# A change to a kernel

A Trainium2 kernel in raw Bass. Each change is traced through the code before it is run; then its result is given, and at the end why.

## The inputs

From the reference program:

~~~python
kernel_name = 'mk_conv_seq_d1_conv_nhwc512_08b3f2'
_drawn_inputs = setup_inputs
def setup_inputs(seed: int = 0):
    np.random.seed(seed)
    _w = jnp.asarray
    def _rec_inputs():
        import jax
        import jax.numpy as jnp
        _gk = jax.random.key(seed)
        x = 7.22e-05 + 1 * jax.random.normal(jax.random.fold_in(_gk, 1), (16, 32, 32, 512), jnp.float32)
        return x
    x = _rec_inputs()
    def _L0_conv_setup():
        import jax, jax.numpy as jnp
        import numpy as np
        CH = 512
        HEADS = 8
        HEAD_CH = 64
        HIDDEN = HEADS * HEAD_CH
        GROUPS = 32
        EPS = 1e-05
        def group_norm(x, scale, offset):
            b, h, w, c = x.shape
            xg = x.reshape(b, h, w, GROUPS, c // GROUPS)
            mean = jnp.mean(xg, axis=(1, 2, 4), keepdims=True)
            var = jnp.var(xg, axis=(1, 2, 4), keepdims=True)
            xg = (xg - mean) * jax.lax.rsqrt(var + EPS)
            return xg.reshape(b, h, w, c) * scale + offset
        key = jax.random.key(seed)
        ks = jax.random.split(key, 6)
        x = jax.random.normal(ks[0], (16, 32, 32, CH), dtype=jnp.float32)
        gn_scale = jnp.ones((CH,), dtype=jnp.float32)
        gn_offset = jnp.zeros((CH,), dtype=jnp.float32)
        w_qkv = jax.random.normal(ks[1], (CH, 3 * HIDDEN), dtype=jnp.float32) * 0.02
        w_out = jax.random.normal(ks[2], (HIDDEN, CH), dtype=jnp.float32) * 0.02
        b_out = jax.random.normal(ks[3], (CH,), dtype=jnp.float32) * 0.02
        return {'x': x, 'gn_scale': gn_scale, 'gn_offset': gn_offset, 'w_qkv': w_qkv, 'w_out': w_out, 'b_out': b_out}
    _L0_conv_all = _L0_conv_setup()
    _L0_conv_in = {k: v for k, v in _L0_conv_all.items() if k in ('gn_scale', 'gn_offset', 'w_qkv', 'w_out', 'b_out', )}
    del _L0_conv_all
    return {
        "x": x,
        "L0_conv_gn_scale": _L0_conv_in["gn_scale"],
        "L0_conv_gn_offset": _L0_conv_in["gn_offset"],
        "L0_conv_w_qkv": _L0_conv_in["w_qkv"],
        "L0_conv_w_out": _L0_conv_in["w_out"],
        "L0_conv_b_out": _L0_conv_in["b_out"],
    }
def setup_inputs(seed=0):
    import zlib
    import numpy as np
    out = dict(_drawn_inputs(seed))
    spreads = {'L0_conv_gn_scale': (1.0, 0.6), 'L0_conv_gn_offset': (0.0, 0.742)}
    factors = {'L0_conv_b_out': 3.014}
    for name, (base, spread) in spreads.items():
        noise = np.random.default_rng([zlib.crc32(name.encode()), seed]).standard_normal(out[name].shape)
        drawn = base * np.exp(spread * noise) if base else spread * noise
        out[name] = jnp.asarray(drawn.astype(out[name].dtype))
    for name, factor in factors.items():
        out[name] = (out[name] * factor).astype(out[name].dtype)
    return out
~~~

## The kernel

This version passes the check below. Parts that the changes do not touch are left out, as marked.

~~~python
import numpy as np
import concourse.bass as bass
from concourse import mybir
from contextlib import ExitStack
F32, F16, I32 = mybir.dt.float32, mybir.dt.float16, mybir.dt.int32
ACT = mybir.ActivationFunctionType
ALU = mybir.AluOpType
AX = mybir.AxisListType
P = 128
B, TOK, CH = 16, 1024, 512
HEADS, HD = 8, 64
GROUP = 16
EPS = 1e-5
CC = CH // P
TB = TOK // P
HALF = 512
VW = 130
LO = HD + 1
PV_COLS = 3 * (LO + HD) + LO
UNITS = 64
TOP = 2.0 ** 14
ROWC = 2.0 ** 15
PLACED = 3 * 16
SHIFT_UP = 8 * float(np.log(2.0))
EXPONENT = 0x7F800000
RSQRT_GUESS = float(0x5F3759DF)
NEWTON = 3
PIECES = 2 * CC
NORMED_MAX = float(GROUP * TOK) ** 0.5
Q_SCALE, K_SCALE, V_SCALE = 3, 4, 5
Q_HI, Q_LO, K_HI, K_LO = range(4)
DVE_STEPS = 7
TOP_LEAD = 6
def head_slot(pair, hh):
    return (pair % 2) * 2 + hh
def rows_of(hh):
    return slice(hh * HD, hh * HD + HD)
def v_slot(head):
    return head + 4 if head < 4 else head - 4
def unit_max(step, u, last=False):
    head, qb = divmod(16 * step + u + TOP_LEAD, TB)
    return [] if last and head == HEADS else [("max", head // 2 % 4, head % 2, qb)]
def unit_shift(step, u, last=False):
    return [("shift", pair, hh, qb // 4) for _, pair, hh, qb in unit_max(step, u, last) if qb % 4 == 3]
def unit_stats(step, u, last=False):
    kind = {(0, 15): "mean", (1, 3): "var"}.get((step, u))
    return [(kind,)] if kind and not last else []
def shift_before(step, u, last=False):
    if u > 0:
        return unit_shift(step, u - 1, last) + unit_stats(step, u - 1, last)
    return unit_shift(step - 1, 15, last) + unit_stats(step - 1, 15, last) if step > 0 else []
JOBS = [["qk"] * 4 + ["out"] * 4, ["qk"] * 4 + ["out"] * 4, ["qk"] * 4 + ["v"] * 4, ["qk"] * 4 + ["v"] * 4]
def unit_job(step, u, first=False, last=False):
    j = u // 2
    kind = JOBS[step][j]
    if kind == "qk":
        return [] if last and step == 3 else [("qk", (step + 1) % 4, "qk"[j % 2], j // 2)]
    if kind == "out":
        return [] if first else [("out", j - 4 + 4 * step)]
    return [] if last else [("v", j - 4 + 4 * (step - 2))]
def job_before(step, u, first=False, last=False):
    return unit_job(step, u - 1, first, last) if u % 2 == 0 and u > 0 else []
TURNS = {(0, 1): ("xt", 0), (0, 3): ("xt", 1), (0, 4): ("ot", 3), (0, 7): ("xt", 2), (0, 9): ("xt", 3),
         (2, 0): ("ot", 0), (2, 8): ("ot", 1), (3, 4): ("ot", 2)}
def unit_turn(step, u, first=False, last=False):
    use = TURNS.get((step, u))
    if use is None or (last and use[0] == "xt") or (first and step == 0 and use[0] == "ot"):
        return []
    return [use]
def ring_of(first=False, last=False):
    ring = []
    for v in range(UNITS):
        ring += [("score", v)] + unit_turn(v // 16, v % 16, first, last)
    return ring
BN_AT = {(0, 5): (0, 2), (0, 7): (4, 6), (0, 11): (1, 3), (0, 13): (5, 7)}
AGGREGATE_AT, NEWTON_AT, COEF_AT = (0, 14), (1, 5), (1, 7)
Z_AT = [(1, 8), (1, 10), (1, 13), (1, 15), (2, 2), (2, 5), (2, 7), (2, 10)]
TANH_AT = [(1, 9), (1, 11), (1, 14), (2, 0), (2, 3), (2, 6), (2, 8), (2, 11)]
SILU_FROM = (1, 10)
BIAS_AT = {(3, 0): 0, (3, 2): 1, (3, 5): 2, (3, 6): 3}
LATE_BIAS_AT = {(1, 0): 4, (1, 2): 5, (1, 6): 6, (1, 8): 7}
def silu_ops(step, u):
    n = 16 * step + u - 16 * SILU_FROM[0] - SILU_FROM[1]
    first = 3 * (n // 2) + 2 * (n % 2)
    return [divmod(k, 4) for k in range(first, first + 2 - n % 2) if 0 <= k < 4 * PIECES]
def image_of_tops(b, step, u):
    return b + (16 * step + u + TOP_LEAD) // (8 * HEADS)
def image_of(use, b, step):
    if use[0] in ("xt", "v") or (use[0] == "qk" and step == 3):
        return b + 1
    if use[0] == "out" or (use[0] == "ot" and step == 0):
        return b - 1
    return b
JOBS_PROLOGUE = [("qk", 0, "qk"[i % 2], i // 2) for i in range(4)] + [("v", t) for t in range(TB)]
PROLOGUE = ([("mean",), ("var",)] + JOBS_PROLOGUE[:4]
            + [use for t in range(TB) for use in [("v", t)] + ([("shift", 0, 0, 0)] if t == 6 else [])
               + ([("max", 0, 0, t - 2)] if t >= 2 else [])])
TOPS = ("max", "shift", "mean", "var")
IMAGE_JOBS = [x for s in range(4) for u in range(0, 16, 2) for x in unit_job(s, u)]
HI_PARTS = ("qk", "v")
class Count:
    PER_IMAGE = {"side": len(IMAGE_JOBS), "hi": sum(x[0] in HI_PARTS for x in IMAGE_JOBS),
                 "top": HEADS * (TB + 2) + 2, "shifts": 2 * HEADS}
    def __init__(self, side=0, hi=0, top=0, shifts=0, ring=0, mark=None, shifted=(0, 0)):
        self.side, self.hi, self.top, self.shifts, self.ring = side, hi, top, shifts, ring
        self.shifted = list(shifted)
        self.mark = dict(mark or {"qk": 0, "v": 0})
    def passed(self, use):
        if use[0] in TOPS:
            self.top = self.top + 1
            if use[0] == "shift":
                self.shifts = self.shifts + 1
                self.shifted[use[3]] = self.top
            return
        self.side = self.side + 1
        self.hi = self.hi + (use[0] in HI_PARTS)
        if use[0] in self.mark:
            self.mark[use[0]] = self.side
    def next_slot(self):
        slot = self.ring % 2
        self.ring = self.ring + 1
        return slot
# ... lines 123 to 128 left out
def wait(eng, sem, count):
    if not isinstance(count, int) or count > 0:
        eng.wait_ge(sem, count)
def conv_attention(nc, x, gamma, beta, w_qkv, w_out, b_out, out):
    x_blocks = x.rearrange("b h w c -> (b h w) c").rearrange("(n p) c -> n p c", p=P)
    out_blocks = out.rearrange("b h w c -> (b h w) c").rearrange("(n p) c -> n p c", p=P)
    ctx = ExitStack()
    with ctx:
        def sb(name, shape, dt):
            return ctx.enter_context(nc.sbuf_tensor(name, shape, dt))
        def ps(name, shape, dt):
            return ctx.enter_context(nc.psum_tensor(name, shape, dt))
        def sem(name):
            return ctx.enter_context(nc.semaphore(name))
# ... lines 143 to 147 left out
        bias = sb("bias", [P, CH], F32)
        wq = sb("wq", [P, 2, CC, 3 * CH], F16)
        wo = sb("wo", [P, 2, CC, CH], F16)
        red = sb("red", [P, 8], F32)
        red_w = sb("red_w", [P, CC], F32)
        top = sb("top", [P, 8], F32)
# ... lines 154 to 157 left out
        cns = sb("cns", [P, 4], F32)
# ... lines 159 to 162 left out
        X = sb("X", [P, 2, CC, TOK], F32)
# ... lines 164 to 174 left out
        QK = sb("QK", [P, 4, TOK], F16)
        QK1 = sb("QK1", [P, 4, 2, TOK], F16)
        QK2 = sb("QK2", [P, 4, 2, TOK], F16)
        V = sb("V", [P, TB, 12, VW], F16)
# ... lines 179 to 182 left out
        Pl = sb("Pl", [P, 4, 2 * HALF], F16)
        pv_sum = sb("pv_sum", [P, 2, 4, LO + HD], F32)
        den = sb("den", [P, 2, 4], F32)
        O32 = sb("O32", [P, 2, TB, P], F32)
        OT = sb("OT", [P, 2, CC, TOK], F16)
        res = sb("res", [P, 4, CH], F32)
        w_stage = V[:, :, :, :].rearrange("p t h c -> p (t h c)")[:, 0:2 * CC * 3 * CH].bitcast(F32).rearrange(
            "p (c n) -> p c n", c=CC)
        wo_stage = P32[:, :, :].rearrange("p a b -> p (a b)").rearrange("p (c n) -> p c n", c=CC)
        w_abs = X[:, 1, :, :].rearrange("p c n -> p (c n)").bitcast(F16)[:, 0:CC * 3 * CH].rearrange(
            "p (c n) -> p c n", c=CC)
        x_first = [x_in[:], z[:], th[:], Ph[:, 0:2, :].rearrange("p a n -> p (a n)").bitcast(F32).rearrange(
            "p (t c) -> p t c", t=2)]
        ST = ps("ST", [P, 2, 2 * HALF], F32)
        PV = ps("PV", [P, 512], F32)
        SD = ps("SD", [P, 512], F32)
        TP = ps("TP", [P, 2 * HALF], F32)
# ... lines 200 to 216 left out
        xt_filled = sem("xt_filled")
        xt_out = sem("xt_out")
        ot_filled = sem("ot_filled")
        ot_hi = sem("ot_hi")
        ot_lo = sem("ot_lo")
        res_loaded = [sem(f"res_loaded{i}") for i in range(4)]
        res_biased = sem("res_biased")
        stored = [sem(f"stored{i}") for i in range(4)]
        side_filled = sem("side_filled")
        placed = [sem(f"placed{i}") for i in range(2)]
        side_hi = sem("side_hi")
        side_drained = sem("side_drained")
        top_filled = sem("top_filled")
        top_drained = sem("top_drained")
# ... lines 231 to 251 left out
        o_normed = sem("o_normed")
        def wait_placed(eng, pairs):
            for hh in range(2):
                wait(eng, placed[hh], PLACED * pairs)
        def prologue_bank(cnt):
            return PV[:] if cnt.side % 2 else SD[:]
        block = ctx.enter_context(nc.Block())
        @block.sync
        def _(sp):
            for i in range(TB // 2):
                src = x_blocks[2 * i:2 * i + 2].rearrange("o p c -> p o c")
                sp.dma_start(x_first[i], src).then_inc(x_loaded[i], 16)
                if i == 0:
                    for dst, values in ((gam, gamma), (bet, beta)):
                        sp.dma_start(dst[:], values.rearrange("(c p) -> p c", p=P), allow_slow_non_contiguous=True
                                     ).then_inc(gn_loaded, 16)
            for c in range(CC):
                sp.dma_start(w_stage[:, c], w_qkv[bass.ts(c, P)]).then_inc(w_loaded[c], 16)
            sp.dma_start(wo_stage, w_out.rearrange("(c p) n -> p c n", p=P)).then_inc(wo_loaded, 16)
            sp.dma_start(bias[:], b_out.rearrange("(o c) -> o c", o=1).to_broadcast([P, CH])
                         ).then_inc(bias_loaded, 16)
            def load_x(image, i):
                src = x_blocks[bass.ds(sp.snap(image * TB + 2 * i), 2)].rearrange("o p c -> p o c")
                wait(sp, xt_filled, 4 * image + i)
                sp.dma_start(x_in[:], src).then_inc(x_loaded[i], 16)
            def load_res(image, t):
                src = x_blocks[bass.ds(sp.snap(image * TB + t), 1)].rearrange("o p c -> p (o c)")
                wait(sp, stored[t % 4], 32 * image + 16 * (t // 4))
                sp.dma_start(res[:, t % 4, :], src).then_inc(res_loaded[t % 4], 16)
            def store(image, t, drained):
                dst = out_blocks[bass.ds(sp.snap(image * TB + t), 1)].rearrange("o p c -> p (o c)")
                wait(sp, side_drained, drained)
                sp.dma_start(dst, res[:, t % 4, :]).then_inc(stored[t % 4], 16)
            def place(pair, cnt):
                sp.wait_ge(side_drained, cnt.mark["qk"])
                for hh in range(2):
                    r, other, slot = rows_of(hh), rows_of(1 - hh), head_slot(pair, hh)
                    for dst, src in ((QK1[r, slot], QK[r, Q_HI:4:K_HI - Q_HI]),
                                     (QK1[other, slot], QK[r, Q_HI:4:K_LO - Q_HI]),
                                     (QK2[r, slot], QK[r, Q_LO:K_HI + 1])):
                        sp.dma_start(dst, src).then_inc(placed[hh], 16)
            def move_v(b):
                sp.wait_ge(pv_done, UNITS * b + 1)
                sp.dma_start(V[:, :, 0:4, :], V[:, :, 8:12, :]).then_inc(v_moved, 16)
            def step(b, s, cnt, first=False, last=False):
                for u in range(16):
                    if u % 2 == 0:
                        for use in unit_job(s, u, first, last):
                            cnt.passed(use)
                    if s == 0 and not last:
                        if u == 0 and first:
                            load_x(b + 1, 0)
                        if u in (1, 3, 7):
                            load_x(b + 1, (1, 3, 7).index(u) + 1)
                    if s == 0 and u == 4:
                        move_v(b)
                    if s == 1 and u == 0 and not first:
                        load_res(b - 1, 7)
                    if s == 2 and u == 4:
                        for t in range(4):
                            load_res(b, t)
                    if u == 7 and not (last and s == 3):
                        place((s + 1) % 4, cnt)
                    if s == 3 and u == 14 and not isinstance(b, int):
                        load_x(b + 2, 0)
                    if u % 2 == 1:
                        for use in unit_job(s, u, first, last):
                            if use[0] == "out":
                                store(b - 1, use[1], cnt.side)
                                if 1 <= use[1] <= 3:
                                    load_res(b - 1, use[1] + 3)
# ... lines 323 to 339 left out
            now = cnt.later(B - 2)
            step(B - 2, 2, now)
            step(B - 2, 3, now)
            for s in range(4):
                step(B - 1, s, now, last=True)
            for t in range(TB):
                now.passed(("out", t))
                store(B - 1, t, now.side)
                if t < 4:
                    load_res(B - 1, t + 4)
            for t in range(4):
                sp.wait_ge(stored[t], 32 * B)
        @block.gpsimd
        def _(pool):
            nc.gpsimd.memset(ident32[:], 0.0).then_inc(const_ready, 1)
            nc.gpsimd.memset(group_mean[:], 1.0 / GROUP).then_inc(const_ready, 1)
            pool.wait_ge(const_ready, 2)
            nc.gpsimd.affine_select(out=ident32[:], in_=ident32[:], compare_op=ALU.not_equal, fill=1.0, base=0,
                                    pattern=[[-1, P]], channel_multiplier=1).then_inc(const_ready, 1)
            grouped = group_mean[:].rearrange("p (g c) -> p g c", c=GROUP)
            nc.gpsimd.affine_select(out=grouped, in_=grouped, compare_op=ALU.is_ge, fill=0.0, base=0,
                                    pattern=[[-GROUP, P // GROUP], [0, GROUP]], channel_multiplier=1
                                    ).then_inc(const_ready, 1)
            pool.wait_ge(const_ready, 4)
            nc.gpsimd.affine_select(out=grouped, in_=grouped, compare_op=ALU.is_ge, fill=0.0, base=GROUP - 1,
                                    pattern=[[GROUP, P // GROUP], [0, GROUP]], channel_multiplier=-1
# ... lines 366 to 370 left out
            def newton(image):
                n = 4 * NEWTON * image
                pool.wait_ge(guess_ready, image + 1)
                for i in range(0, 4 * NEWTON, 4):
                    nc.gpsimd.tensor_tensor(nt[:, 0, :], root, root, ALU.mult).then_inc(newton_step, 1)
                    pool.wait_ge(newton_step, n + i + 1)
                    nc.gpsimd.tensor_tensor(nt[:, 1, :], nt[:, 0, :], half_v, ALU.mult).then_inc(newton_step, 1)
                    pool.wait_ge(newton_step, n + i + 2)
                    nc.gpsimd.tensor_tensor(nt[:, 0, :], three_halves, nt[:, 1, :], ALU.subtract
                                            ).then_inc(newton_step, 1)
                    pool.wait_ge(newton_step, n + i + 3)
                    nc.gpsimd.tensor_tensor(root, root, nt[:, 0, :], ALU.mult).then_inc(newton_step, 1)
                    pool.wait_ge(newton_step, n + i + 4)
# ... lines 384 to 388 left out
            def silu(image, par, i, op):
                c, half = i % CC, i // CC
                n = 3 * PIECES * (image - 1) + 3 * i
                if op == 0:
                    pool.wait_ge(silu_ready, PIECES * image + i + 1)
                    nc.gpsimd.tensor_tensor(th[:, i % 2], z[:, i % 2], th[:, i % 2], ALU.mult).then_inc(silu_step, 1)
                if op == 1:
                    pool.wait_ge(silu_step, n + 1)
                    nc.gpsimd.tensor_tensor(xn[:, par, c, half, 0], z[:, i % 2], th[:, i % 2], ALU.add
                                            ).then_inc(silu_step, 1)
                if op == 2:
                    pool.wait_ge(silu_step, n + 2)
                    nc.gpsimd.tensor_tensor(z[:, i % 2], z[:, i % 2], th[:, i % 2], ALU.add).then_inc(silu_step, 1)
                if op == 3:
                    pool.wait_ge(silu_step, n + 3)
                    nc.gpsimd.tensor_tensor(xn[:, par, c, half, 1], z[:, i % 2], xn[:, par, c, half, 0],
                                            ALU.subtract).then_inc(xn_lo, 1)
            def add_bias(image, t):
                pool.wait_ge(res_loaded[t % 4], 32 * image + 16 * (t // 4) + 16)
                nc.gpsimd.tensor_tensor(res[:, t % 4, :], res[:, t % 4, :], bias[:], ALU.add
                                        ).then_inc(res_biased, 1)
            def low_probs(b, v):
                pool.wait_ge(exp_done, UNITS * b + v + 1)
                wait(pool, pv_done, UNITS * b + v - 3)
                nc.gpsimd.tensor_tensor(Pl[:, v % 4, HALF:], P32[:, v % 2, HALF:], Ph[:, v % 4, HALF:], ALU.subtract
                                        ).then_inc(lo_pool, 1)
            def normalise(b, half):
                pool.wait_ge(den_ready, 16 * b + half + 1)
                pair, hh, q = half // 4 % 4, half // 2 % 2, half % 2
                if hh == q == 0:
                    wait(pool, ot_filled, 4 * b + half // 4 - 1)
                nc.gpsimd.tensor_tensor(O32[:, pair % 2, 4 * q:4 * q + 4, rows_of(hh)],
                                        pv_sum[:, half % 2, :, 0:HD],
                                        den[:, half % 2, :].unsqueeze(2).to_broadcast([P, 4, HD]), ALU.mult
                                        ).then_inc(o_normed, 1)
            def step(b, s, par, first=False, last=False):
                for u in range(16):
                    v = 16 * s + u
                    if not (first and v == 0):
                        low_probs(b, v - 1)
                    if v % 4 == 3 and not (first and v == 3):
                        normalise(b, v // 4 - 1)
                    if (s, u) == NEWTON_AT and not last:
                        newton(b + 1)
                    for i, op in [] if last else silu_ops(s, u):
                        silu(b + 1, 1 - par, i, op)
                    if (s, u) in BIAS_AT:
                        add_bias(b, BIAS_AT[s, u])
                    if (s, u) in LATE_BIAS_AT and not first:
                        add_bias(b - 1, LATE_BIAS_AT[s, u])
            newton(0)
            for i in range(PIECES):
                low_xn(0, 0, i)
            pool.wait_ge(bias_loaded, 16)
            step(0, 0, 0, first=True)
            step(0, 1, 0, first=True)
# ... lines 445 to 454 left out
            step(B - 2, 2, 0)
            step(B - 2, 3, 0)
            for s in range(4):
                step(B - 1, s, 1, last=True)
            low_probs(B - 1, UNITS - 1)
            normalise(B - 1, 15)
            for t in range(4, 8):
                add_bias(B - 1, t)
        @block.scalar
        def _(act):
            def side(use, image, cnt, bank=SD[:]):
                if use[0] in HI_PARTS:
                    act.wait_ge(side_filled, cnt.side + 1)
                if use[0] == "qk":
                    _, pair, which, half = use
                    wait_placed(act, 4 * image + pair)
                    hi, col = (Q_HI, Q_SCALE) if which == "q" else (K_HI, K_SCALE)
                    nc.scalar.activation(QK[:, hi, bass.ts(half, HALF)], bank, ACT.Identity,
                                         scale=sc[:, col:col + 1]).then_inc(side_hi, 1)
                if use[0] == "v":
                    wait(act, v_moved, 16 * image)
                    nc.scalar.activation(V[:, use[1], 4:12, 0:HD],
                                         bank.rearrange("p (h d) -> p h d", d=HD), ACT.Identity,
                                         scale=sc[:, V_SCALE:V_SCALE + 1]).then_inc(side_hi, 1)
                cnt.passed(use)
# ... lines 480 to 514 left out
            def step(b, s, par, cnt, first=False, last=False):
                for u in range(16):
                    v = 16 * s + u
                    if v % 4 == 2 and not (first and v == 2):
                        sums_out(b, v // 4 - 1)
                    for use in job_before(s, u, first, last):
                        side(use, image_of(use, b, s), cnt)
                    exponentials(b, v, cnt)
                    for use in unit_turn(s, u, first, last):
                        turned(use, image_of(use, b, s), 1 - par, cnt)
                    if (s, u) in TANH_AT and not last:
                        silu_tanh(b + 1, 1 - par, TANH_AT.index((s, u)))
                    if (s, u) in Z_AT and not last:
                        silu_z(b + 1, 1 - par, Z_AT.index((s, u)))
                for use in unit_job(s, 15, first, last):
                    side(use, image_of(use, b, s), cnt)
# ... lines 531 to 569 left out
        def _(dve):
            steps = [0]
            def then(ins):
                steps[0] += 1
                ins.then_inc(setup_step, 1)
                dve.wait_ge(setup_step, steps[0])
# ... lines 576 to 582 left out
            def side(use, image, cnt, bank=SD[:]):
                kind = use[0]
                dve.wait_ge(side_filled, cnt.side + 1)
                if kind in HI_PARTS:
                    dve.wait_ge(side_hi, cnt.hi + 1)
                if kind == "qk":
                    _, pair, which, half = use
                    cols = bass.ts(half, HALF)
                    wait_placed(dve, 4 * image + pair)
                    hi, lo, col = (Q_HI, Q_LO, Q_SCALE) if which == "q" else (K_HI, K_LO, K_SCALE)
                    nc.vector.scalar_tensor_tensor(out=QK[:, lo, cols], in0=bank, scalar=sc[:, col:col + 1],
                                                   in1=QK[:, hi, cols], op0=ALU.mult,
                                                   op1=ALU.subtract).then_inc(side_drained, 1)
                if kind == "v":
                    wait(dve, v_moved, 16 * image)
                    nc.vector.scalar_tensor_tensor(
                        out=V[:, use[1], 4:12, LO:LO + HD], in0=bank.rearrange("p (h d) -> p h d", d=HD),
                        scalar=sc[:, V_SCALE:V_SCALE + 1], in1=V[:, use[1], 4:12, 0:HD],
                        op0=ALU.mult, op1=ALU.subtract).then_inc(side_drained, 1)
                if kind == "out":
                    dve.wait_ge(res_biased, TB * image + use[1] + 1)
                    nc.vector.scalar_tensor_tensor(out=res[:, use[1] % 4, :], in0=SD[:],
                                                   scalar=cns[:, 1:2], in1=res[:, use[1] % 4, :],
                                                   op0=ALU.mult, op1=ALU.add).then_inc(side_drained, 1)
                cnt.passed(use)
            def low_output(pair, image, slot):
                dve.wait_ge(ot_filled, 4 * image + pair + 1)
                dve.wait_ge(ot_hi, 4 * image + pair + 1)
                nc.vector.tensor_tensor(OT[:, 1, pair, :], ST[:, slot], OT[:, 0, pair, :], ALU.subtract
                                        ).then_inc(ot_lo, 1)
            def shifts(hh, half, cnt):
                blocks = slice(4 * half, 4 * half + 4)
                dve.wait_ge(top_drained, cnt.top)
                nc.vector.tensor_scalar(ms[:, hh, blocks], mx[:, hh, blocks], cns[:, 3:4], -1.0 / (HD * ROWC),
                                        ALU.subtract, ALU.mult).then_inc(shift_ready, 1)
            def top_use(use, image, cnt):
                dve.wait_ge(top_filled, cnt.top + 1)
                if use[0] == "mean":
                    n = DVE_STEPS * image
                    nc.vector.tensor_copy(gmean, TP[:, 0:CC]).then_inc(top_drained, 1)
                    dve.wait_ge(top_drained, cnt.top + 1)
                    nc.vector.tensor_tensor(dev, mv[:, :, 0], gmean, ALU.subtract).then_inc(dve_step, 1)
                    dve.wait_ge(dve_step, n + 1)
                    nc.vector.tensor_tensor(dev2, dev, dev, ALU.mult).then_inc(dve_step, 1)
                    dve.wait_ge(dve_step, n + 2)
                    nc.vector.tensor_tensor(vd, dev2, mv[:, :, 1], ALU.add).then_inc(dev_ready, 1)
                elif use[0] == "var":
                    n = DVE_STEPS * image + 2
                    nc.vector.tensor_scalar(veps, TP[:, 0:CC], EPS, None, ALU.add
                                            ).then_inc(top_drained, 1)
                    dve.wait_ge(top_drained, cnt.top + 1)
                    nc.vector.tensor_scalar(half_v, veps, 0.5, None, ALU.mult)
                    nc.vector.tensor_scalar(half_bits.bitcast(I32), veps.bitcast(I32), 1, None,
                                            ALU.logical_shift_right).then_inc(dve_step, 1)
                    dve.wait_ge(dve_step, n + 1)
                    nc.vector.tensor_scalar(root.bitcast(I32), half_bits.bitcast(I32), -1.0, RSQRT_GUESS,
                                            ALU.mult, ALU.add).then_inc(guess_ready, 1)
                elif use[0] == "max":
                    _, pair, hh, qb = use
                    nc.vector.reduce_max(mx[:, hh, qb:qb + 1], TP[:], AX.X).then_inc(top_drained, 1)
                else:
                    _, pair, hh, half = use
                    r = rows_of(1 - hh)
                    nc.vector.tensor_copy(QK2[r, head_slot(pair, hh), 0, bass.ts(half, HALF)], TP[r, 0:HALF]
                                          ).then_inc(top_drained, 1)
                cnt.passed(use)
                if use[0] == "max" and use[3] in (3, 7):
                    shifts(use[2], use[3] // 4, cnt)
# ... lines 651 to 656 left out
            def aggregate(image):
                for c in range(CC):
                    aggr = nc.vector.bn_aggr(mv[:, c, :], st[:, c, :])
                aggr.then_inc(chan_stats, 1)
                dve.wait_ge(chan_stats, image + 1)
            def coefficients(image):
                n = DVE_STEPS * image + 3
                dve.wait_ge(newton_step, 4 * NEWTON * (image + 1))
                nc.vector.tensor_tensor(a_c, gam[:], root, ALU.mult).then_inc(dve_step, 1)
                dve.wait_ge(dve_step, n + 1)
                nc.vector.tensor_tensor(ma_c, gmean, a_c, ALU.mult).then_inc(dve_step, 1)
                dve.wait_ge(dve_step, n + 2)
                nc.vector.tensor_tensor(b_c, bet[:], ma_c, ALU.subtract).then_inc(dve_step, 1)
                dve.wait_ge(dve_step, n + 3)
                nc.vector.tensor_scalar(ah, a_c, 0.5, None, ALU.mult)
                nc.vector.tensor_scalar(bh, b_c, 0.5, None, ALU.mult).then_inc(dve_step, 1)
                dve.wait_ge(dve_step, n + 4)
                nc.vector.tensor_scalar(az, ah, sc[:, 2:3], None, ALU.mult)
                nc.vector.tensor_scalar(bz, bh, sc[:, 2:3], None, ALU.mult).then_inc(coef_ready, 1)
            def silu(image, par, i):
                c, half = i % CC, i // CC
                dve.wait_ge(silu_ready, PIECES * image + i + 1)
                nc.vector.scalar_tensor_tensor(out=z[:, i % 2], in0=th[:, i % 2], scalar=1.0, in1=z[:, i % 2],
                                               op0=ALU.add, op1=ALU.mult).then_inc(xn_f32, 1)
                dve.wait_ge(xn_f32, PIECES * image + i + 1)
                nc.vector.tensor_copy(xn[:, par, c, half, 0], z[:, i % 2]).then_inc(xn_hi, 1)
            def low_probs(b, v):
                dve.wait_ge(exp_done, UNITS * b + v + 1)
                wait(dve, pv_done, UNITS * b + v - 3)
                nc.vector.tensor_tensor(Pl[:, v % 4, 0:HALF], P32[:, v % 2, 0:HALF], Ph[:, v % 4, 0:HALF],
                                        ALU.subtract).then_inc(lo_dve, 1)
            def sums(b, half):
                dve.wait_ge(pv_out, 16 * b + half + 1)
                nc.vector.reciprocal(den[:, half % 2, :], pv_sum[:, half % 2, :, HD])
                nc.vector.tensor_tensor(pv_sum[:, half % 2, 0:3, 0:HD], pv_sum[:, half % 2, 0:3, 0:HD],
                                        pv_sum[:, half % 2, 0:3, LO:LO + HD], ALU.add).then_inc(den_ready, 1)
            def step(b, s, par, cnt, first=False, last=False):
                turned = []
                for u in range(16):
                    v = 16 * s + u
                    if (s, u) == AGGREGATE_AT and not last:
                        dve.wait_ge(bn_done, b + 2)
                    for use in (shift_before(s, u, last) if not (first and v == 0) else []):
                        top_use(use, b + 1, cnt)
                    for use in job_before(s, u, first, last):
                        side(use, image_of(use, b, s), cnt)
                    for use, slot in turned:
                        low_output(use[1], image_of(use, b, s), slot)
                    if not (first and v == 0):
                        low_probs(b, v - 1)
                    if v % 4 == 3 and not (first and v == 3):
                        sums(b, v // 4 - 1)
                    for use in unit_max(s, u, last):
                        top_use(use, b + 1, cnt)
                    cnt.next_slot()
                    turned = [(use, cnt.next_slot()) for use in unit_turn(s, u, first, last)]
                    turned = [(use, slot) for use, slot in turned if use[0] == "ot"]
                    if not last:
                        if (s, u) in BN_AT:
                            for i in BN_AT[s, u]:
                                channel_stats(b + 1, 1 - par, i)
                        if (s, u) == AGGREGATE_AT:
                            aggregate(b + 1)
                        if (s, u) == COEF_AT:
                            coefficients(b + 1)
                for use in unit_job(s, 15, first, last):
                    side(use, image_of(use, b, s), cnt)
            nc.vector.memset(QK2[:, :, 1, :], ROWC)
            nc.vector.memset(three_halves, 1.5)
            dve.wait_ge(const_ready, 5)
            nc.vector.tensor_copy(ident16[:], ident32[:])
            dve.wait_ge(gn_loaded, 32)
# ... lines 729 to 735 left out
            def w_maximum(c):
                dve.wait_ge(w_loaded[c], 16)
                then(nc.vector.tensor_reduce(red_w[:, c:c + 1], w_stage[:, c], AX.X, ALU.max,
                                             apply_absolute_value=True))
# ... lines 740 to 824 left out
            for s in range(4):
                step(B - 1, s, 1, now, last=True)
            low_probs(B - 1, UNITS - 1)
            sums(B - 1, 15)
            low_output(3, B - 1, now.next_slot())
            for t in range(TB):
                side(("out", t), B - 1, now)
        @block.tensor
        def _(pe):
            PASSES = [(c, i, j) for c in range(CC) for i, j in ((0, 0), (0, 1), (1, 0))]
            def three_passes(bank, stationary, moving, part):
                for c, i, j in PASSES if part is None else PASSES[:6] if part == 0 else PASSES[6:]:
                    ins = nc.tensor.matmul(bank, stationary(i, c), moving(j, c),
                                           start=(c == 0 and i + j == 0), stop=(c == CC - 1 and i == 1))
                return ins
            def top_use(use, image, cnt):
                wait(pe, top_drained, cnt.top)
                if use[0] == "max":
                    _, pair, hh, qb = use
                    slot = head_slot(pair, hh)
                    if qb == 0:
                        pe.wait_ge(placed[hh], PLACED * (4 * image + pair + 1))
                    for kh in range(2):
                        ins = nc.tensor.matmul(TP[:, bass.ts(kh, HALF)], QK1[:, slot, 0, bass.ts(qb, P)],
                                               QK1[:, slot, 1, bass.ts(kh, HALF)], start=True, stop=True)
                if use[0] == "shift":
                    _, pair, hh, half = use
                    pe.wait_ge(shift_ready, cnt.shifts + 1)
                    for i in range(4):
                        qb = 4 * half + i
                        ins = nc.tensor.matmul(TP[:, bass.ts(i, P)], ms[:, hh, qb:qb + 1].to_broadcast([P, P]),
                                               ident16[:], start=True, stop=True)
                if use[0] == "mean":
                    pe.wait_ge(chan_stats, image + 1)
                    ins = nc.tensor.matmul(TP[:, 0:CC], group_mean[:], mv[:, :, 0], start=True, stop=True)
                if use[0] == "var":
                    pe.wait_ge(dev_ready, image + 1)
                    ins = nc.tensor.matmul(TP[:, 0:CC], group_mean[:], vd, start=True, stop=True)
                ins.then_inc(top_filled, 1)
                cnt.passed(use)
            def side(use, image, par, cnt, part=None, bank=SD[:], banks=1):
                kind = use[0]
                if part != 1:
                    wait(pe, side_drained, cnt.side + 1 - banks)
                if kind in ("qk", "v") and part != 1:
                    half = use[3] if kind == "qk" else use[1] // 4
                    pe.wait_ge(xn_lo, PIECES * image + CC * (half + 1))
                if kind == "qk":
                    _, pair, which, half = use
                    col = pair * P + (0 if which == "q" else CH)
                    ins = three_passes(bank, lambda i, c: wq[:, i, c, col:col + P],
                                       lambda j, c: xn[:, par, c, half, j], part)
                if kind == "v":
                    half, block = divmod(use[1], TB // 2)
                    ins = three_passes(bank, lambda i, c: xn[:, par, c, half, i, bass.ts(block, P)],
                                       lambda j, c: wq[:, j, c, 2 * CH:3 * CH], part)
                if kind == "out":
                    if part != 1:
                        pe.wait_ge(ot_lo, 4 * image + 4)
                    ins = three_passes(bank, lambda i, c: OT[:, i, c, bass.ts(use[1], P)],
                                       lambda j, c: wo[:, j, c, :], part)
                if part == 0:
                    return
                ins.then_inc(side_filled, 1)
                cnt.passed(use)
            def turn(use, image, slot, blocks):
                if use[0] == "xt":
                    pe.wait_ge(x_loaded[use[1]], 16 * (image + 1))
                    for t in range(2):
                        for c in range(CC):
                            ins = nc.tensor.transpose(ST[:, slot, bass.ts(2 * c + t, P)],
                                                      blocks[:, t, bass.ts(c, P)], ident32[:])
                    ins.then_inc(xt_filled, 1)
                else:
                    pe.wait_ge(o_normed, 16 * image + 4 * (use[1] + 1))
                    for t in range(TB):
                        ins = nc.tensor.transpose(ST[:, slot, bass.ts(t, P)], O32[:, use[1] % 2, t, :], ident32[:])
                    ins.then_inc(ot_filled, 1)
            def wait_ring(entry, b, first, last):
                ring = ring_of(first, last)
# ... lines 905 to 927 left out
            def times_v(b, v, cnt):
                head, kp = v // 8, v % 4
                pe.wait_ge(exp_done, UNITS * b + v + 1)
                if kp == 0:
                    wait(pe, pv_out, 16 * b + v // 4)
                if v == 0:
                    pe.wait_ge(side_drained, cnt.mark["v"])
                if v == 32:
                    pe.wait_ge(v_moved, 16 * (b + 1))
                for i in range(2):
                    pe.wait_ge(lo_pool if i else lo_dve, UNITS * b + v + 1)
                    kb = 2 * kp + i
                    for qb in range(4):
                        at, to = i * HALF + qb * P, qb * (LO + HD)
                        v_all = V[:, kb, v_slot(head), :]
                        probs_hi, probs_lo = Ph[:, v % 4, at:at + P], Pl[:, v % 4, at:at + P]
                        products = [(slice(to, to + LO + HD), probs_hi, v_all[:, 0:LO + HD])]
                        if qb == 3:
                            products = [(slice(to, to + LO), probs_hi, v_all[:, 0:LO]),
                                        (slice(to, to + HD), probs_hi, v_all[:, LO:LO + HD])]
                        products.append((slice(to, to + LO), probs_lo, v_all[:, 0:LO]))
                        for n, (cols, stationary, moving) in enumerate(products):
                            ins = nc.tensor.matmul(PV[:, cols], stationary, moving, start=kb == qb == n == 0,
                                                   stop=kb == TB - 1, skip_group_check=True)
                ins.then_inc(pv_done, 1)
            def step(b, s, par, cnt, first=False, last=False):
                for u in range(16):
                    v = 16 * s + u
                    before = (b, v - 2) if v >= 2 else (b - 1, UNITS + v - 2)
                    wait_ring(("score", v), b, first, last)
                    scores(b, v, cnt.next_slot(), cnt)
                    for use in unit_turn(s, u, first, last):
                        wait_ring(use, b, first, last)
                        turn(use, image_of(use, b, s), cnt.next_slot(), x_in)
                    if u % 2 == 0:
                        if not (first and v < 2):
                            times_v(*before, cnt)
                        for use in unit_max(s, u, last):
                            top_use(use, image_of_tops(b, s, u), cnt)
                        for use in unit_job(s, u, first, last):
                            side(use, image_of(use, b, s), par_of(use, s, par), cnt, part=0)
                    else:
                        for use in unit_max(s, u, last):
                            top_use(use, image_of_tops(b, s, u), cnt)
                        for use in unit_job(s, u, first, last):
                            side(use, image_of(use, b, s), par_of(use, s, par), cnt, part=1)
                        if not (first and v < 2):
                            times_v(*before, cnt)
                        for use in unit_shift(s, u, last):
                            top_use(use, b, cnt)
                        for use in unit_stats(s, u, last):
                            top_use(use, b + 1, cnt)
            def par_of(use, s, par):
                return 1 - par if use[0] == "v" or (use[0] == "qk" and s == 3) else par
            cnt = Count()
            pe.wait_ge(const_ready, 5)
            for i in range(TB // 2):
                wait(pe, xt_out, i - 1)
                turn(("xt", i), 0, cnt.next_slot(), x_first[i])
            top_use(("mean",), 0, cnt)
# ... lines 988 to 1018 left out
            step(B - 2, 3, 0, now)
            for s in range(4):
                step(B - 1, s, 1, now, last=True)
            for v in (UNITS - 2, UNITS - 1):
                times_v(B - 1, v, now)
            turn(("ot", 3), B - 1, now.next_slot(), x_in)
            for t in range(TB):
                side(("out", t), B - 1, 1, now)
_INS = ["x", "L0_conv_gn_scale", "L0_conv_gn_offset", "L0_conv_w_qkv", "L0_conv_w_out", "L0_conv_b_out"]
def kernel(**inputs):
    import concourse.bacc as bacc
    from concourse.bass_utils import run_bass_kernel_spmd as run
    nc = bacc.Bacc("TRN2", target_bir_lowering=False, num_devices=1)
    arrays, args = {}, []
    for name in _INS:
        a = np.ascontiguousarray(inputs[name])
        arrays[f"in_{name}"] = a
        args.append(nc.dram_tensor(f"in_{name}", a.shape, mybir.dt.from_np(a.dtype), kind="ExternalInput").ap())
    args.append(nc.dram_tensor("out_0", (B, 32, 32, CH), F32, kind="ExternalOutput").ap())
    conv_attention(nc, *args)
    return run(nc, [arrays], core_ids=[0]).results[0]["out_0"]
~~~

## The check

Each version is built for the chip and then run in the instruction-level simulator with its race detector on. The run must end, and the outputs must be finite and agree with the reference within bounds. A version can fail by a data race, a semaphore race, a deadlock, NaN or inf, wrong values, a read of memory that it has not written, or a refusal by the build. The simulator fills memory that was never written with NaN and refuses most reads of bytes that still belong to an earlier tile.

## Change 1, to the kernel above

~~~diff
--- before.py
+++ after.py
@@ -60,6 +60,8 @@
     return [] if last else [("v", j - 4 + 4 * (step - 2))]
 def job_before(step, u, first=False, last=False):
     return unit_job(step, u - 1, first, last) if u % 2 == 0 and u > 0 else []
+def unit_part(step, u, last=False):
+    return [("part", u % TB, u // TB)] if last and step == 3 else []
 TURNS = {(0, 1): ("xt", 0), (0, 3): ("xt", 1), (0, 4): ("ot", 3), (0, 7): ("xt", 2), (0, 9): ("xt", 3),
          (2, 0): ("ot", 0), (2, 8): ("ot", 1), (3, 4): ("ot", 2)}
 def unit_turn(step, u, first=False, last=False):
@@ -186,6 +188,7 @@
         O32 = sb("O32", [P, 2, TB, P], F32)
         OT = sb("OT", [P, 2, CC, TOK], F16)
         res = sb("res", [P, 4, CH], F32)
+        res_end = X[:, 0, :, :].rearrange("p c n -> p (c n)").rearrange("p (t n) -> p t n", t=TB)
         w_stage = V[:, :, :, :].rearrange("p t h c -> p (t h c)")[:, 0:2 * CC * 3 * CH].bitcast(F32).rearrange(
             "p (c n) -> p c n", c=CC)
         wo_stage = P32[:, :, :].rearrange("p a b -> p (a b)").rearrange("p (c n) -> p c n", c=CC)
@@ -220,6 +223,7 @@
         ot_hi = sem("ot_hi")
         ot_lo = sem("ot_lo")
         res_loaded = [sem(f"res_loaded{i}") for i in range(4)]
+        res_end_loaded = [sem(f"res_end_loaded{half}") for half in range(2)]
         res_biased = sem("res_biased")
         stored = [sem(f"stored{i}") for i in range(4)]
         side_filled = sem("side_filled")
@@ -255,6 +259,8 @@
                 wait(eng, placed[hh], PLACED * pairs)
         def prologue_bank(cnt):
             return PV[:] if cnt.side % 2 else SD[:]
+        def end_bank(t):
+            return (TP[:, 0:HALF], TP[:, HALF:], SD[:])[t % 3]
         block = ctx.enter_context(nc.Block())
         @block.sync
         def _(sp):
@@ -278,6 +284,14 @@
                 src = x_blocks[bass.ds(sp.snap(image * TB + t), 1)].rearrange("o p c -> p (o c)")
                 wait(sp, stored[t % 4], 32 * image + 16 * (t // 4))
                 sp.dma_start(res[:, t % 4, :], src).then_inc(res_loaded[t % 4], 16)
+            def load_end(half):
+                blocks = slice((B - 1) * TB + 4 * half, (B - 1) * TB + 4 * half + 4)
+                sp.dma_start(res_end[:, 4 * half:4 * half + 4], x_blocks[blocks].rearrange("o p c -> p o c")
+                             ).then_inc(res_end_loaded[half], 16)
+            def store_end(t, drained):
+                dst = out_blocks[(B - 1) * TB + t:(B - 1) * TB + t + 1].rearrange("o p c -> p (o c)")
+                sp.wait_ge(side_drained, drained)
+                sp.dma_start(dst, res_end[:, t]).then_inc(stored[t % 4], 16)
             def store(image, t, drained):
                 dst = out_blocks[bass.ds(sp.snap(image * TB + t), 1)].rearrange("o p c -> p (o c)")
                 wait(sp, side_drained, drained)
@@ -295,6 +309,8 @@
                 sp.dma_start(V[:, :, 0:4, :], V[:, :, 8:12, :]).then_inc(v_moved, 16)
             def step(b, s, cnt, first=False, last=False):
                 for u in range(16):
+                    for use in unit_part(s, u, last):
+                        cnt.passed(use)
                     if u % 2 == 0:
                         for use in unit_job(s, u, first, last):
                             cnt.passed(use)
@@ -308,8 +324,10 @@
                     if s == 1 and u == 0 and not first:
                         load_res(b - 1, 7)
                     if s == 2 and u == 4:
-                        for t in range(4):
+                        for t in range(0 if last else 4):
                             load_res(b, t)
+                    if last and s in (1, 2) and u == 2:
+                        load_end(s - 1)
                     if u == 7 and not (last and s == 3):
                         place((s + 1) % 4, cnt)
                     if s == 3 and u == 14 and not isinstance(b, int):
@@ -343,10 +361,8 @@
             for s in range(4):
                 step(B - 1, s, now, last=True)
             for t in range(TB):
-                now.passed(("out", t))
-                store(B - 1, t, now.side)
-                if t < 4:
-                    load_res(B - 1, t + 4)
+                now.passed(("part", t, 2))
+                store_end(t, now.side)
             for t in range(4):
                 sp.wait_ge(stored[t], 32 * B)
         @block.gpsimd
@@ -407,6 +423,9 @@
                 pool.wait_ge(res_loaded[t % 4], 32 * image + 16 * (t // 4) + 16)
                 nc.gpsimd.tensor_tensor(res[:, t % 4, :], res[:, t % 4, :], bias[:], ALU.add
                                         ).then_inc(res_biased, 1)
+            def add_bias_end(t):
+                pool.wait_ge(res_end_loaded[t // 4], 16)
+                nc.gpsimd.tensor_tensor(res_end[:, t], res_end[:, t], bias[:], ALU.add).then_inc(res_biased, 1)
             def low_probs(b, v):
                 pool.wait_ge(exp_done, UNITS * b + v + 1)
                 wait(pool, pv_done, UNITS * b + v - 3)
@@ -432,8 +451,10 @@
                         newton(b + 1)
                     for i, op in [] if last else silu_ops(s, u):
                         silu(b + 1, 1 - par, i, op)
-                    if (s, u) in BIAS_AT:
+                    if (s, u) in BIAS_AT and not last:
                         add_bias(b, BIAS_AT[s, u])
+                    if last and s == 2 and u >= TB:
+                        add_bias_end(u - TB)
                     if (s, u) in LATE_BIAS_AT and not first:
                         add_bias(b - 1, LATE_BIAS_AT[s, u])
             newton(0)
@@ -458,8 +479,6 @@
                 step(B - 1, s, 1, last=True)
             low_probs(B - 1, UNITS - 1)
             normalise(B - 1, 15)
-            for t in range(4, 8):
-                add_bias(B - 1, t)
         @block.scalar
         def _(act):
             def side(use, image, cnt, bank=SD[:]):
@@ -605,6 +624,16 @@
                                                    scalar=cns[:, 1:2], in1=res[:, use[1] % 4, :],
                                                    op0=ALU.mult, op1=ALU.add).then_inc(side_drained, 1)
                 cnt.passed(use)
+            def part(use, cnt, bank=SD[:]):
+                _, t, n = use
+                dve.wait_ge(side_filled, cnt.side + 1)
+                if n == 0:
+                    dve.wait_ge(res_biased, TB * (B - 1) + t + 1)
+                else:
+                    dve.wait_ge(side_drained, cnt.side + 1 - TB)
+                nc.vector.scalar_tensor_tensor(out=res_end[:, t], in0=bank, scalar=cns[:, 1:2], in1=res_end[:, t],
+                                               op0=ALU.mult, op1=ALU.add).then_inc(side_drained, 1)
+                cnt.passed(use)
             def low_output(pair, image, slot):
                 dve.wait_ge(ot_filled, 4 * image + pair + 1)
                 dve.wait_ge(ot_hi, 4 * image + pair + 1)
@@ -700,6 +729,8 @@
                         top_use(use, b + 1, cnt)
                     for use in job_before(s, u, first, last):
                         side(use, image_of(use, b, s), cnt)
+                    for use in unit_part(s, u - 1, last) if u > 0 else []:
+                        part(use, cnt)
                     for use, slot in turned:
                         low_output(use[1], image_of(use, b, s), slot)
                     if not (first and v == 0):
@@ -719,6 +750,8 @@
                             aggregate(b + 1)
                         if (s, u) == COEF_AT:
                             coefficients(b + 1)
+                for use in unit_part(s, 15, last):
+                    part(use, cnt)
                 for use in unit_job(s, 15, first, last):
                     side(use, image_of(use, b, s), cnt)
             nc.vector.memset(QK2[:, :, 1, :], ROWC)
@@ -828,7 +861,7 @@
             sums(B - 1, 15)
             low_output(3, B - 1, now.next_slot())
             for t in range(TB):
-                side(("out", t), B - 1, now)
+                part(("part", t, 2), now, end_bank(t))
         @block.tensor
         def _(pe):
             PASSES = [(c, i, j) for c in range(CC) for i, j in ((0, 0), (0, 1), (1, 0))]
@@ -885,6 +918,17 @@
                                        lambda j, c: wo[:, j, c, :], part)
                 if part == 0:
                     return
+                ins.then_inc(side_filled, 1)
+                cnt.passed(use)
+            def part(use, cnt, bank=SD[:], banks=1):
+                _, t, n = use
+                pairs = ((0, 1), (2,), (3,))[n]
+                pe.wait_ge(side_drained, cnt.side + 1 - banks)
+                pe.wait_ge(ot_lo, 4 * (B - 1) + pairs[-1] + 1)
+                for c in pairs:
+                    for i, j in ((0, 0), (0, 1), (1, 0)):
+                        ins = nc.tensor.matmul(bank, OT[:, i, c, bass.ts(t, P)], wo[:, j, c, :],
+                                               start=(c == pairs[0] and i + j == 0), stop=(c == pairs[-1] and i == 1))
                 ins.then_inc(side_filled, 1)
                 cnt.passed(use)
             def turn(use, image, slot, blocks):
@@ -966,11 +1010,15 @@
                             top_use(use, image_of_tops(b, s, u), cnt)
                         for use in unit_job(s, u, first, last):
                             side(use, image_of(use, b, s), par_of(use, s, par), cnt, part=0)
+                        for use in unit_part(s, u, last):
+                            part(use, cnt)
                     else:
                         for use in unit_max(s, u, last):
                             top_use(use, image_of_tops(b, s, u), cnt)
                         for use in unit_job(s, u, first, last):
                             side(use, image_of(use, b, s), par_of(use, s, par), cnt, part=1)
+                        for use in unit_part(s, u, last):
+                            part(use, cnt)
                         if not (first and v < 2):
                             times_v(*before, cnt)
                         for use in unit_shift(s, u, last):
@@ -1022,8 +1070,9 @@
             for v in (UNITS - 2, UNITS - 1):
                 times_v(B - 1, v, now)
             turn(("ot", 3), B - 1, now.next_slot(), x_in)
+            pe.wait_ge(top_drained, now.top)
             for t in range(TB):
-                side(("out", t), B - 1, 1, now)
+                part(("part", t, 2), now, end_bank(t), banks=3)
 _INS = ["x", "L0_conv_gn_scale", "L0_conv_gn_offset", "L0_conv_w_qkv", "L0_conv_w_out", "L0_conv_b_out"]
 def kernel(**inputs):
     import concourse.bacc as bacc
~~~

### Trace

1. Hunks in order.
   - `unit_part` yields `("part", u % 8, u // 8)` in step 3 of the last image.
   - `res_end` is a view of `X[:, 0]` as [P, 8, 512] F32. Two semaphores `res_end_loaded` are added.
   - `end_bank(t)` picks TP low, TP high or SD.
   - sync: `load_end` and `store_end` are added. For the last image, `load_res` of t=0..3 and the old tail are dropped, and parts are counted.
   - gpsimd: `add_bias_end` in step 2 at u=8..15 replaces `add_bias` for the last image.
   - vector: `part` accumulates a bank into `res_end[:, t]`, in step 3 and in the tail.
   - tensor: `part` does the out projection over pairs (0,1), then (2,), then (3,). The tail waits on `top_drained` and uses `banks=3`.

2. Shape and legality. `X[:, 0]` holds 4*1024 = 4096 F32 and 8*512 = 4096, so the view is exact and SBUF does not grow. TP is 1024 F32, two 2 KiB banks; ST (4), PV, SD and TP (2) fill the 8 banks, so `TP[:, HALF:]` is a whole bank and each 512-column matmul stays in one. The vector op has one PSUM input and one SBUF input, the form `side` has for "out". GpSimd adds SBUF to SBUF only. The DMAs take blocks 120..123 and 124..127 with 2 KiB rows. All are legal.

3. Does anyone still use `X[:, 0]` when `load_end(0)` writes it at image 15, s=1, u=2, with no explicit wait? Image 15 runs with par 1 and image 14 with par 0 (`step(B - 2, 3, 0)`). The calls `silu_z(b + 1, 1 - par, ...)` and `channel_stats(b + 1, 1 - par, i)` thus use half 0 for image 14, during image 13, and half 1 for image 15, during image 14. In image 15 the xt turns, z and stats are suppressed by `last`. Their bodies are left out, so the half index is taken from the argument.

4. Is that old use ordered before the DMA? Image 14's z leads to `silu_ready`, then gpsimd's `xn_lo`, then PE's `xn_lo` wait, then `side_filled`, then vector's `side_drained`. Sync waited on `side_drained` for stores and `place` throughout image 14, and `move_v` waits `pv_done` of 15*64+1. Vector's statistics reads feed `chan_stats`, waited on before the coefficients that z needs. The chain closes the question for the printed lines.

5. Bias counts. Images 0..14 give 8*15 = 120 `res_biased`, the last four being late adds in image 15, step 1. `add_bias_end(0)` makes 121 and t=7 makes 128. Vector waits `TB * (B - 1) + t + 1`: 121 for t=0, 128 for t=7. Gpsimd waits 16 on `res_end_loaded[t // 4]`, one DMA each, issued at s=1 and s=2, u=2; sync reaches those points without needing gpsimd's step 2 past u=8. The removed tail adds and the `BIAS_AT` adds go with the removed `load_res` calls, so no wait remains unmet.

6. Side counts. Let S be the count after step 3. Last-image step 3 has no other jobs (`qk` and `v` return []), so PE, sync and vector each count 16 parts in the same order. Vector takes part u at u+1, and part 15 after the loop. ScalarE does not count parts; its only printed `side_filled` wait is for `HI_PARTS`, none of which follow.

7. Can PE and vector block each other in step 3? At u=0 PE waits until the step 2 jobs have drained and `ot_lo` is 62; ot 1 turns at (2,8) and its low part comes at (2,9). At u=8, n=1 asks 63; ot 2 turns at (3,4) and its low part is vector's u=5. A middle trip: PE u=6 waits for part(5), which vector does at its u=6 after the shift use PE issued at u=5 if any, and before `low_probs` of that unit. Vector's earlier u=5 items need PE's max at u=5 and unit 52's probabilities, all before PE's u=6 part. At u=8 vector must first do `sums` at u=7, which needs `sums_out` at unit 54 and `times_v` of unit 51, issued by PE at u=5. No cycle appears in the printed lines; `exponentials` and `wait_ring` are left out but their inputs are unchanged.

8. PSUM reuse in step 3: `banks=1` gives a wait on `cnt.side`, so each SD product is drained before the next starts. The `start` flag falls once, on the first pair with i=j=0, and `stop` on the last pair with i=1. The three products per pair match `PASSES`, and the three groups together cover pairs 0,1,2,3 once each.

9. Tail banks. PE waits for `cnt.side - 2`. For t=0 this is S-2, on TP low: (7,1) in SD may be undrained, a different bank. For t=2 the wait is S, so (7,1) has left SD. For t=3 it is S+1, so t=0 has left TP low; t=7 waits S+5, so t=4 has left TP high. Is TP itself free at t=0? `pe.wait_ge(top_drained, now.top)` covers it: the last max and shift are at u=9 (54+9=63), which vector drains at u=9 and u=10. So the PE-write against VectorE-read collision the Trainium skill warns of on one bank × quadrant does not occur.

10. Vector accumulation on `res_end[:, t]`. For n≥1 the wait is `cnt.side + 1 - TB`. With t=0, n=2, count S, it asks S-7, exactly the completion of (0,1), which had index S-8. For n=1, t=7, it likewise names (7,0). The Trainium skill says DRAIN does not make a same-engine read-after-write safe, and this wait supplies the semaphore.

11. OT in the tail. PE asks `ot_lo` of 64, raised by `low_output(3, ...)`, which vector does before its first tail part. Earlier parts read pairs 0..2 while ScalarE and vector write pair 3, so they do not overlap. The last reads of image 14's OT pair 3 were the out jobs of steps 0 and 1, drained well before.

12. Stores. `store_end(t, now.side)` waits S+t+1, the completion of (t,2). Do the stores on `stored[t % 4]`, now without waits between them, make an ambiguous wait? The Trainium skill warns about partial counts when DMAs share a semaphore; the only later wait is `32 * B` = 512, two stores per image per slot times 16 images, the full total. `load_res(14, 7)` asked 32*14+16 before these stores were issued. Nothing rewrites `res` after the removed loads, so their waits are not missed.

13. Weighing: no fault stands. The values are the same sum in three fp32 pieces plus bias and residual. The riskiest new access is `load_end(0)` into `X[:, 0]`, closed by the parity arguments and the `side_drained` chain of step 4; next is TP reuse, closed by the `top_drained` wait. The unseen bodies of `silu_z`, `turned` and `channel_stats` leave some doubt. The forecast is a pass.

Verdict before the run: it passes the check (chance of passing: 88 in 100).

### Result

The version passed the check. It also gave the right result on a Trainium2 chip.

## Why change 1 passed

A near version failed with a semaphore race:

~~~text
SemaphoreRace: Pool (I-2352) waits for semaphore $127 res_loaded0 >= 496, which can be met by SP (I-537) (incremented it to 496) and also by SP (I-541) (incremented it to 512): on hardware the wait may pass after either.
~~~

From that version to this one:

~~~diff
--- before.py
+++ after.py
@@ -224,4 +224,5 @@
         ot_lo = sem("ot_lo")
         res_loaded = [sem(f"res_loaded{i}") for i in range(4)]
+        res_end_loaded = [sem(f"res_end_loaded{half}") for half in range(2)]
         res_biased = sem("res_biased")
         stored = [sem(f"stored{i}") for i in range(4)]
@@ -284,7 +285,8 @@
                 wait(sp, stored[t % 4], 32 * image + 16 * (t // 4))
                 sp.dma_start(res[:, t % 4, :], src).then_inc(res_loaded[t % 4], 16)
-            def load_end(t):
-                src = x_blocks[(B - 1) * TB + t:(B - 1) * TB + t + 1].rearrange("o p c -> p (o c)")
-                sp.dma_start(res_end[:, t], src).then_inc(res_loaded[t % 4], 16)
+            def load_end(half):
+                blocks = slice((B - 1) * TB + 4 * half, (B - 1) * TB + 4 * half + 4)
+                sp.dma_start(res_end[:, 4 * half:4 * half + 4], x_blocks[blocks].rearrange("o p c -> p o c")
+                             ).then_inc(res_end_loaded[half], 16)
             def store_end(t, drained):
                 dst = out_blocks[(B - 1) * TB + t:(B - 1) * TB + t + 1].rearrange("o p c -> p (o c)")
@@ -323,6 +325,8 @@
                         load_res(b - 1, 7)
                     if s == 2 and u == 4:
-                        for t in range(TB if last else 4):
-                            load_end(t) if last else load_res(b, t)
+                        for t in range(0 if last else 4):
+                            load_res(b, t)
+                    if last and s in (1, 2) and u == 2:
+                        load_end(s - 1)
                     if u == 7 and not (last and s == 3):
                         place((s + 1) % 4, cnt)
@@ -421,5 +425,5 @@
                                         ).then_inc(res_biased, 1)
             def add_bias_end(t):
-                pool.wait_ge(res_loaded[t % 4], 32 * (B - 1) + 16 * (t // 4) + 16)
+                pool.wait_ge(res_end_loaded[t // 4], 16)
                 nc.gpsimd.tensor_tensor(res_end[:, t], res_end[:, t], bias[:], ALU.add).then_inc(res_biased, 1)
             def low_probs(b, v):
~~~

The easiest place to break was the loading of the last image's residual rows. `load_end(half)` issues one DMA per half, each with its own semaphore, and `add_bias_end` waits `pool.wait_ge(res_end_loaded[t // 4], 16)`. Each semaphore gets a single increment, so 16 can be met in only one way and means that all of that half has landed.

In the near version `load_end(t)` raised `res_loaded[t % 4]`, and the loop issued t=0..7 together. Blocks 0 and 4 both raised `res_loaded0`, with no wait between them. For t=0 the wait was 32*15 + 0 + 16 = 496; the two DMAs bring the count to 496 and 512. That is the message: Pool waits for 496, SP (I-537) makes it 496 and SP (I-541) 512.

The message states the rule, and the Trainium skill's DMA page gives the reason: engines finish independently, so a later DMA's partial increments can fill an earlier one's count.

In the kernel before the change, `load_res` waited for `stored[t % 4]` before the second load of a slot. That store follows the drain that needed the biased row, so the second increment came after the wait. Rows in `res_end` have separate places and lost that wait.

The trace in hindsight. The forecast was right. Step 5 decided it: "Gpsimd waits 16 on `res_end_loaded[t // 4]`, one DMA each" is the line that separates this version from the near one, though the trace ranked `load_end(0)` into `X[:, 0]` as riskier.

Recounted: `res_biased` 120, 121 and 128; tail waits S-2, S, S+1 and S+5; `stored` 32*16 = 512.

Step 3 rested on the left-out bodies of `silu_z` and `channel_stats`, step 7 on `exponentials` and `wait_ring`. The simulator's pass settles the `X[:, 0]` reuse, the tail banks and the absence of deadlock as the checker sees them; the chip run gave the right result.

To carry over. When loads into a recycled buffer are moved to separate places and issued together, check that no two of them in flight raise one semaphore whose intermediate value is waited for; the removed reuse wait may have been what separated their increments.
